# A change to a kernel

A Trainium2 kernel in raw Bass. Each change is traced through the code before it is run; then its result is given, and at the end why.

## The inputs

The reference program's inputs, by name, type and shape:

~~~text
x: float32 [16, 128, 128]
ctx_1024: float32 [16, 128, 128]
L0_xattn_Wq: float32 [128, 128]
L0_xattn_bq: float32 [128]
L0_xattn_Wk: float32 [128, 128]
L0_xattn_bk: float32 [128]
L0_xattn_Wv: float32 [128, 128]
L0_xattn_bv: float32 [128]
L0_xattn_Wo: float32 [128, 128]
L0_xattn_bo: float32 [128]
L0_ffn_Wr: float32 [128, 16]
L0_ffn_Wg: float32 [16, 128, 64]
L0_ffn_Wu: float32 [16, 128, 64]
L0_ffn_Wd: float32 [16, 64, 128]
L0_ffn_Sg: float32 [128, 128]
L0_ffn_Su: float32 [128, 128]
L0_ffn_Sd: float32 [128, 128]
~~~

## The kernel

This version passes the check below. Parts that the changes do not touch are left out, as marked.

~~~python
from contextlib import ExitStack
import numpy as np
import concourse.bass as bass
from concourse import mybir
F32 = mybir.dt.float32
F32R = mybir.dt.float32r
F16 = mybir.dt.float16
BF16 = mybir.dt.bfloat16
ALU = mybir.AluOpType
ACT = mybir.ActivationFunctionType
AX_X = mybir.AxisListType.X
P = 128
H, DH = 16, 8
HG = 4
NHG = H // HG
NB = 2
T = NB * P
E, FE = 16, 64
NCH = E * FE // P + 1
SHARED = NCH - 1
PAIRS = SHARED // 2
EPS = 1e-5
BIAS_A = 1000.0
BIAS_SCALE = 16384.0
SPLIT_SLOPES = 7
SMALL_SLOPES = 4
SROWS = 4 * DH
ZROWS = 96
AROWS = ZROWS + 2
def at_start(i):
    return isinstance(i, int) and i == 0
def slopes():
    hh = np.arange(1, H + 1, dtype=np.float32)
    return np.exp(-np.power(np.float32(5000.0), (hh - 1) / (H - 1) * np.float32(0.8))).astype(np.float32)
def constants():
    i = np.arange(P)
    dist = ((BIAS_A + np.abs(i[:, None] - i[None, :])) / BIAS_SCALE).astype(np.float16)
    return {"c_ident": np.eye(P, dtype=np.float32), "c_dist": dist}
def xattn_moe_kernel(nc, x, ctxT, wqkvoT, bqk, bv, bo, wgT, wuT, wd, wr, c_ident, c_dist, out):
    NG = x.shape[1] // NB
    m = slopes().astype(np.float64) * BIAS_SCALE
    m_hi = m.astype(np.float16)
    m_lo = (m - m_hi.astype(np.float64)).astype(np.float16)
    q_scale = float(1.0 / np.sqrt(np.float32(DH)))
    stack = ExitStack()
    with stack:
        def sb(name, shape, dt=F32):
            return stack.enter_context(nc.sbuf_tensor(name, shape, dt))
        def psum(name, shape):
            return stack.enter_context(nc.psum_tensor(name, shape, F32))
        def sem(name):
            return stack.enter_context(nc.semaphore(name))
        x_all = sb("x_all", [P, NG * NB, P])
# ... lines 54 to 56 left out
        bv_rep, bo_rep = sb("bv_rep", [P, P]), sb("bo_rep", [P, P])
        wg_sb, wu_sb, wd_sb = sb("wg_sb", [P, NCH, P]), sb("wu_sb", [P, NCH, P]), sb("wd_sb", [P, NCH, P])
        wr_sb = sb("wr_sb", [P, E])
# ... lines 60 to 62 left out
        ident, ident16 = sb("ident", [P, P]), sb("ident16", [P, P], F16)
        dist16 = sb("dist16", [P, P], F16)
        slope_hi = sb("slope_hi", [P, SPLIT_SLOPES, P], F16)
        slope_lo = sb("slope_lo", [P, SPLIT_SLOPES, P], F16)
        slope_small = sb("slope_small", [P, SMALL_SLOPES, P], BF16)
        neg_half, eps_sb = sb("neg_half", [P, NB]), sb("eps_sb", [P, NB])
        ctx_all = sb("ctx_all", [P, NG * T])
# ... lines 70 to 74 left out
        stacks_sb = sb("stacks_sb", [AROWS, H, 2, T], F16)
        qs, ks = stacks_sb[:, :, 0], stacks_sb[:, :, 1]
# ... lines 77 to 100 left out
        cw_dram = nc.dram_tensor("cw_dram", [NG, E, T], F32, kind="Internal").ap()
# ... lines 102 to 111 left out
        s_x, s_wqkvo, s_small, s_const, s_wexp = (sem(n) for n in ("s_x", "s_wqkvo", "s_small", "s_const", "s_wexp"))
        s_ctx, s_stack, s_cwd, s_crep, s_out = (sem(n) for n in ("s_ctx", "s_stack", "s_cwd", "s_crep", "s_out"))
        s_nm = [sem("s_nm0"), sem("s_nm1")]
        pool_setup, dve_setup, act_setup = sem("pool_setup"), sem("dve_setup"), sem("act_setup")
        xT_mm, qk_mm, v_mm, s_mm, nm_mm, st_mm, pv_mm, pvT_mm, aT_mm, o_mm, x2T_mm, lg_mm, cwT_mm, up_mm, dn_mm = (
            sem(n) for n in ("xT_mm", "qk_mm", "v_mm", "s_mm", "nm_mm", "st_mm", "pv_mm", "pvT_mm", "aT_mm", "o_mm",
                             "x2T_mm", "lg_mm", "cwT_mm", "up_mm", "dn_mm"))
# ... lines 119 to 121 left out
        st1_sb, mv1_sb, xn_sb, qklo_sb, v_sb, max_sb, nh_sb, ns_sb, rden_sb, attn_sb, x1_sb, st2_sb, mv2_sb, x2n_sb = (
            sem(n) for n in ("st1_sb", "mv1_sb", "xn_sb", "qklo_sb", "v_sb", "max_sb", "nh_sb", "ns_sb", "rden_sb",
                             "attn_sb", "x1_sb", "st2_sb", "mv2_sb", "x2n_sb"))
        x2lo_sb, lmax_sb, lsh_sb, route_sb, cw_sb, tg_sb, hid_sb, y_sb = (
            sem(n) for n in ("x2lo_sb", "lmax_sb", "lsh_sb", "route_sb", "cw_sb", "tg_sb", "hid_sb", "y_sb"))
        ve1_sb, rstd1_sb, xb_sb, ve2_sb, rstd2_sb, hc_sb, pairs_sb, ctx_sb = (
            sem(n) for n in ("ve1_sb", "rstd1_sb", "xb_sb", "ve2_sb", "rstd2_sb", "hc_sb", "pairs_sb", "ctx_sb"))
        own = sem("pool_own")
        stack_pads = sem("stack_pads")
        ROUTE = 6
        def run_steps(eng, step):
            step(0, 1, 2, 3)
            with eng.Fori(0, (NG - 4) // 2) as turn:
                for k in range(1, 3):
                    step(*(turn * 2 + (k + i) for i in range(4)))
            step(NG - 3, NG - 2, NG - 1, None)
            step(NG - 2, NG - 1, None, None)
            step(NG - 1, None, None, None)
        block = stack.enter_context(nc.Block())
        @block.sync
        def _(sp):
            def stacks(p):
                if not at_start(p):
                    sp.wait_ge(st_mm, 2 * NHG * p)
                sp.wait_ge(pairs_sb, 3 * p + 3)
                if at_start(p):
                    sp.wait_ge(stack_pads, 3)
                for t in range(4):
                    sp.dma_start(stacks_sb[DH * t:DH * (t + 1)].rearrange("d h k t -> d h (k t)"),
                                 qk_parts[:, t].rearrange("p k t -> p (k t)")).then_inc(s_stack, 16)
            def shift_rows(a, b):
                sp.wait_ge(nm_sb, 2 * a + b + 1)
                sp.dma_start(qs[ZROWS:AROWS, :, b * P:(b + 1) * P], nmT[:, b, :]).then_inc(s_nm[b], 16)
            def spread_weights(f):
                if not at_start(f):
                    sp.wait_ge(hc_sb, PAIRS * f)
                sp.wait_ge(cwT_sb, f + 1)
                sp.dma_start(cw_dram[f], cwT[:]).then_inc(s_cwd, 16)
                sp.wait_ge(s_cwd, 16 * f + 16)
                for odd in range(2):
                    src = bass.AP(cw_dram.tensor, f * (E * T) + odd * T, [[0, FE], [2 * T, E // 2], [1, T]])
                    sp.dma_start(crep[FE * odd:FE * (odd + 1), :, :], src).then_inc(s_crep, 16)
            def store(f):
                sp.wait_ge(y_sb, f + 1)
                sp.dma_start(out[:, bass.ds(f * NB, NB), :], x1_all[:, bass.ds(f * NB, NB), :]).then_inc(s_out, 16)
            def step(f, a, p, q):
                if a is not None:
                    shift_rows(a, 0)
                    shift_rows(a, 1)
                if f is not None:
                    spread_weights(f)
                if f is not None and not at_start(f):
                    store(f - 1)
                if p is not None:
                    stacks(p)
            sp.dma_start(x_all[:, 0:NB, :], x[:, 0:NB, :]).then_inc(s_x, 16)
            sp.dma_start(ident[:], c_ident).then_inc(s_const, 16)
            sp.dma_start(wT[:], wqkvoT).then_inc(s_wqkvo, 16)
            sp.dma_start(bqk_sb[:], bqk).then_inc(s_wqkvo, 16)
            sp.dma_start(ctx_all[:, 0:T], ctxT[:, 0:T]).then_inc(s_ctx, 16)
            sp.dma_start(dist16[:], c_dist).then_inc(s_const, 16)
            sp.dma_start(bv_rep[:], bass.AP(bv.tensor, 0, [[0, P], [1, P]])).then_inc(s_small, 16)
            sp.dma_start(bo_rep[:], bass.AP(bo.tensor, 0, [[0, P], [1, P]])).then_inc(s_small, 16)
            step(None, None, 0, 1)
            sp.wait_ge(s_x, 16)
            sp.dma_start(x_all[:, NB:, :], x[:, NB:, :]).then_inc(s_x, 16)
            sp.wait_ge(s_ctx, 16)
            sp.dma_start(ctx_all[:, T:], ctxT[:, T:]).then_inc(s_ctx, 16)
            sp.dma_start(wg_sb[:], wgT).then_inc(s_wexp, 16)
            sp.dma_start(wu_sb[:], wuT).then_inc(s_wexp, 16)
            sp.dma_start(wr_sb[:], wr).then_inc(s_wexp, 16)
            sp.dma_start(wd_sb[:], wd).then_inc(s_wexp, 16)
            step(None, 0, 1, 2)
            run_steps(sp, step)
            store(NG - 1)
            sp.wait_ge(s_out, 16 * NG)
        @block.tensor
        def _(pe):
            mm = nc.tensor.matmul
            def project_x(p):
                pe.wait_ge(xn_sb, p + 1)
                if at_start(p):
                    pe.wait_ge(s_const, 32)
                for b in range(NB):
                    last = nc.tensor.transpose(ps_xT[:, b * P:(b + 1) * P], xn[:, b, :], ident[:])
                last.then_inc(xT_mm, 1)
            def project_q(p):
                pe.wait_ge(xT_sb, p + 1)
                if at_start(p):
                    pe.wait_ge(dve_setup, 2)
                    pe.wait_ge(s_wqkvo, 32)
                mm(ps_qk[:, 0:T], wT[:, 0, :], xnT[:], start=True, stop=True)
            def project_k(p):
                if at_start(p):
                    pe.wait_ge(s_ctx, 16)
                elif isinstance(p, int) and p == 1:
                    pe.wait_ge(s_ctx, 32)
                mm(ps_qk[:, T:2 * T], wT[:, 1, :], ctx_all[:, bass.ds(p * T, T)], start=True, stop=True).then_inc(qk_mm, 1)
            def project_v(p):
                pe.wait_ge(ctx_sb, p + 1)
                if not at_start(p):
                    pe.wait_ge(max_sb, 2 * NHG * p)
                for b in range(NB):
                    last = mm(ps_v[:, b * P:(b + 1) * P], ctx_g[:, b * P:(b + 1) * P], wT[:, 2, :], start=True, stop=True)
                last.then_inc(v_mm, 1)
            def scores(a, b, g, p=None):
                bank, n = ps_s[g % 2], 2 * NHG * a + NHG * b + g
                if b == 0 and g == 0:
                    pe.wait_ge(s_stack, 64 * a + 64)
                    if p is not None:
                        pe.wait_ge(xT_sb, p + 1)
                    if at_start(a):
                        pe.wait_ge(own, 8)
                        pe.wait_ge(stack_pads, 3)
                elif b == 0 and g == 1:
                    pe.wait_ge(v_sb, a + 1)
                else:
                    pe.wait_ge(max_sb, n - 1)
                if g == 0:
                    mm(bank[:], dist16[:], slope_hi[:, 0:HG, :], start=True, stop=False, skip_group_check=True)
                for h in range(HG * g, HG * g + HG):
                    o = (h - HG * g) * P
                    last = mm(bank[:, o:o + P], qs[0:ZROWS, h, b * P:(b + 1) * P], ks[0:ZROWS, h, b * P:(b + 1) * P],
                              start=(g > 0), stop=True, skip_group_check=True)
                last.then_inc(s_mm, 1)
            def shift_T(a, b):
                pe.wait_ge(ns_sb, 2 * a + b + 1)
                if b == 1:
                    pe.wait_ge(nm_sb, 2 * a + 1)
                nc.tensor.transpose(ps_nm, nsplit[:, b, :, :].rearrange("p s h -> p (s h)"), ident16[:]).then_inc(nm_mm, 1)
            def scores_T(a, b, g, f=None, p=None):
                bank = ps_st[g % 2]
                if f is not None:
                    pe.wait_ge(lsh_sb, f + 1)
                if p is not None:
                    pe.wait_ge(qklo_sb, 2 * p + 2)
                if at_start(a) and b == 0:
# ... lines 259 to 299 left out
            def values_T(a, b):
                pe.wait_ge(pvev_sb, 2 * a + b + 1)
                for l in range(4):
                    last = nc.tensor.transpose(ps_pv[:, l * P:(l + 1) * P], pv_sb[:, l * P:(l + 1) * P], ident[:])
                last.then_inc(pvT_mm, 1)
            def attention_T(a, b, f):
                pe.wait_ge(attn_sb, 2 * a + b + 1)
                if not (at_start(a) and b == 0):
                    pe.wait_ge(x1_sb, 2 * a + b)
                if f is not None and not at_start(f):
                    pe.wait_ge(y_sb, f)
                nc.tensor.transpose(ps_aT, attn[:], ident[:]).then_inc(aT_mm, 1)
            def project_out(a, b):
                pe.wait_ge(aT_sb, 2 * a + b + 1)
                mm(ps_o, attnT[:], wT[:, 3, :], start=True, stop=True).then_inc(o_mm, 1)
            def expert_in_T(f):
                pe.wait_ge(x2n_sb, NB * f + NB)
                for b in range(NB):
                    last = nc.tensor.transpose(ps_x2T[:, b * P:(b + 1) * P], x2n[:, b, :], ident[:])
                last.then_inc(x2T_mm, 1)
            def router(f):
                for b in range(NB):
                    for n, (u, w) in enumerate(((x2_lo, wr_hi), (x2_hi, wr_lo), (x2_hi, wr_hi))):
                        last = mm(ps_lg[:, b * E:(b + 1) * E], u[:, b * P:(b + 1) * P], w[:], start=(n == 0), stop=(n == 2))
                last.then_inc(lg_mm, 1)
            def weights_T(f, a):
                pe.wait_ge(cw_sb, f + 1)
                if a is not None:
                    pe.wait_ge(nm_sb, 2 * a + 2)
                for b in range(NB):
                    last = nc.tensor.transpose(ps_cwT[:, b * P:(b + 1) * P], cw[:, b, :], ident[:])
                last.then_inc(cwT_mm, 1)
            def up(f, c):
                if c == 0:
                    pe.wait_ge(x2hi_sb, f + 1)
                    if at_start(f):
                        pe.wait_ge(act_setup, 3)
                        pe.wait_ge(dve_setup, 5)
                if not (at_start(f) and c < 2):
                    pe.wait_ge(hid_sb, NCH * f + max(c - 1, 0))
                gate_up = ((wg_hi, wg_lo), (wu_hi, wu_lo))
                for k, weights in enumerate(gate_up):
                    for n, w in enumerate(weights):
                        mm(ps_up[c % 2][:, k, :], w[:, c, :], x2_hi[:], start=(k == 0 and n == 0), stop=False,
                           skip_group_check=True)
                if c == 0:
                    pe.wait_ge(x2lo_sb, f + 1)
                for k, (hi, _) in enumerate(gate_up):
                    last = mm(ps_up[c % 2][:, k, :], hi[:, c, :], x2_lo[:], start=False, stop=True, skip_group_check=True)
                last.then_inc(up_mm, 1)
            def down(f, chunks, out_product=None):
                for c in chunks:
                    if c == 0:
                        if at_start(f):
                            pe.wait_ge(pool_setup, 1)
                        if out_product is not None:
                            pe.wait_ge(x1_sb, 2 * out_product + 2)
                    if c == SHARED:
                        pe.wait_ge(hid_sb, NCH * f + NCH)
                    elif c % 2 == 0:
                        pe.wait_ge(hc_sb, PAIRS * f + c // 2 + 1)
                    for b in range(NB):
                        last = mm(ps_dn[:, b * P:(b + 1) * P], hid[:, c, b * P:(b + 1) * P], wd_sb[:, c, :],
                                  start=(c == 0 and b == 0), stop=(c == SHARED), skip_group_check=True)
                    last.then_inc(dn_mm, 1)
            def step(f, a, p, q):
                fs, as_, ps, qs_ = f is not None, a is not None, p is not None, q is not None
                def late_down(*chunks):
                    if fs and not at_start(f): down(f - 1, chunks, f)
                if as_: scores(a, 0, 0, p)
                late_down(0)
# ... lines 371 to 375 left out
                if as_: scores(a, 0, 2)
                if fs: expert_in_T(f)
                if as_: scores(a, 0, 3)
                if fs: up(f, 0)
# ... lines 380 to 405 left out
                if as_:
# ... lines 407 to 410 left out
                    scores_T(a, 1, 2)
                if fs: up(f, 6)
                if as_:
                    scores_T(a, 1, 3)
                    attention_T(a, 0, f)
                if qs_: project_x(q)
                if fs: up(f, 7)
                if as_:
                    weigh_values(a, 1)
                    project_out(a, 0)
                if fs: up(f, 8)
                if as_: values_T(a, 1)
                if ps: project_v(p)
                if as_:
                    attention_T(a, 1, f)
                    project_out(a, 1)
            step(None, None, None, 0)
            step(None, None, 0, 1)
            step(None, 0, 1, 2)
            run_steps(pe, step)
            down(NG - 1, range(NCH))
        @block.scalar
        def _(act):
            fn = nc.scalar.activation
            def x_T(p):
                act.wait_ge(xT_mm, p + 1)
                fn(xnT[:], ps_xT, ACT.Copy).then_inc(xT_sb, 1)
            def qk_high(p):
                act.wait_ge(qk_mm, p + 1)
                if at_start(p):
                    act.wait_ge(dve_setup, 2)
                else:
                    act.wait_ge(s_stack, 64 * p)
                for k in range(2):
                    fn(qk_parts[:, 0, k, :], ps_qk[:, k * T:(k + 1) * T], ACT.Identity, bias=bqk_sb[:, k:k + 1]).then_inc(qkhi_sb, 1)
            def shift_copy(a, b):
                act.wait_ge(nm_mm, 2 * a + b + 1)
                if not at_start(a):
                    act.wait_ge(s_nm[b], 16 * a)
                fn(nmT[:, b, :], ps_nm, ACT.Copy).then_inc(nm_sb, 1)
            def exponential(a, b, g):
                act.wait_ge(st_mm, 2 * NHG * a + NHG * b + g + 1)
                if g == 0 and not at_start(a):
                    act.wait_ge(pv_mm, 2 * a + b - 1)
                fn(probs[:, b, g * HG * P:(g + 1) * HG * P], ps_st[g % 2][:], ACT.Exp).then_inc(exp_sb, 1)
            def values_copy(a, b):
                act.wait_ge(pv_mm, 2 * a + b + 1)
                if not (at_start(a) and b == 0):
                    act.wait_ge(pvT_mm, 2 * a + b)
                fn(pv_sb[:], ps_pv[:], ACT.Copy).then_inc(pvev_sb, 1)
            def attention_copy(a, b):
                act.wait_ge(aT_mm, 2 * a + b + 1)
                if not (at_start(a) and b == 0):
                    act.wait_ge(o_mm, 2 * a + b)
                fn(attnT[:], ps_aT, ACT.Copy).then_inc(aT_sb, 1)
            def x2_high(f):
                act.wait_ge(x2T_mm, f + 1)
                if not at_start(f):
                    act.wait_ge(up_mm, NCH * f)
                fn(x2_hi[:], ps_x2T, ACT.Copy).then_inc(x2hi_sb, 1)
            def router_exp(f):
                act.wait_ge(lsh_sb, f + 1)
                if not at_start(f):
                    act.wait_ge(route_sb, ROUTE * f)
                fn(le[:], lsh[:], ACT.Exp).then_inc(lexp_sb, 1)
            def weights_copy(f):
                act.wait_ge(cwT_mm, f + 1)
                if not at_start(f):
                    act.wait_ge(s_cwd, 16 * f)
                fn(cwT[:], ps_cwT, ACT.Copy).then_inc(cwT_sb, 1)
            def tanh(f, c):
                act.wait_ge(up_mm, NCH * f + c + 1)
                if not (at_start(f) and c < 2):
                    act.wait_ge(tg_sb, NCH * f + max(c - 1, 0))
                fn(th[:, c % 2, :], ps_up[c % 2][:, 0, :], ACT.Tanh, scale=0.5).then_inc(tanh_sb, 1)
            def step(f, a, p, q):
                fs, as_, ps, qs_ = f is not None, a is not None, p is not None, q is not None
                if fs: x2_high(f)
                if ps: qk_high(p)
                if fs:
                    tanh(f, 0)
                    tanh(f, 1)
                if as_: shift_copy(a, 0)
                if fs:
                    tanh(f, 2)
                    router_exp(f)
                    tanh(f, 3)
                if as_:
                    exponential(a, 0, 0)
                    shift_copy(a, 1)
                    exponential(a, 0, 1)
                if fs: tanh(f, 4)
                if as_: exponential(a, 0, 2)
                if fs: weights_copy(f)
                if as_: exponential(a, 0, 3)
                if fs: tanh(f, 5)
                if as_:
                    exponential(a, 1, 0)
                    values_copy(a, 0)
                    exponential(a, 1, 1)
                    exponential(a, 1, 2)
                    exponential(a, 1, 3)
                if fs: tanh(f, 6)
                if as_: attention_copy(a, 0)
                if qs_: x_T(q)
                if fs: tanh(f, 7)
                if as_: values_copy(a, 1)
                if fs: tanh(f, 8)
                if as_: attention_copy(a, 1)
            nc.scalar.preload_act_table(ACT.Exp)
            step(None, None, None, 0)
            step(None, None, 0, 1)
            act.wait_ge(s_wexp, 64)
            fn(wg_hi[:], wg_sb[:], ACT.Copy).then_inc(act_setup, 1)
            fn(wu_hi[:], wu_sb[:], ACT.Copy).then_inc(act_setup, 1)
            fn(wr_hi[:], wr_sb[:], ACT.Copy).then_inc(act_setup, 1)
            step(None, 0, 1, 2)
            run_steps(act, step)
        @block.vector
        def _(dve):
            v = nc.vector
            def carry_wait():
                v.memset(carrier[:], 0.0)
            def norm1_stats(p):
                if at_start(p):
                    dve.wait_ge(s_x, 16)
                elif isinstance(p, int) and p == 1:
                    dve.wait_ge(s_x, 32)
                for b in range(NB):
                    v.bn_stats(stats1[:, b, :], x_all[:, p * NB + b, :]).then_inc(st1_sb, 1)
            def norm1_mean(p):
                dve.wait_ge(st1_sb, NB * p + NB)
                if not at_start(p):
                    dve.wait_ge(ve1_sb, p)
                carry_wait()
                for b in range(NB):
                    v.bn_aggr(mv1[:, b, :], stats1[:, b, :]).then_inc(mv1_sb, 1)
            def norm1(p):
                dve.wait_ge(rstd1_sb, p + 1)
                dve.wait_ge(mv1_sb, NB * p + NB)
                if not at_start(p):
                    dve.wait_ge(xT_mm, p)
                for b in range(NB):
                    last = v.tensor_scalar(xn[:, b, :], x_all[:, p * NB + b, :], mv1[:, b, 0:1], rstd1[:, b:b + 1],
                                           ALU.subtract, ALU.mult)
                last.then_inc(xn_sb, 1)
            def qk_low(p, k):
                dve.wait_ge(qkhi_sb, 2 * p + 2)
                if not at_start(p):
                    dve.wait_ge(s_stack, 64 * p)
                v.scalar_tensor_tensor(out=qk_parts[:, 1, k, :], in0=ps_qk[:, k * T:(k + 1) * T], scalar=bqk_sb[:, k:k + 1],
                                       in1=qk_parts[:, 0, k, :], op0=ALU.add, op1=ALU.subtract).then_inc(qklo_sb, 1)
            def values(p):
                dve.wait_ge(v_mm, p + 1)
                if not at_start(p):
                    dve.wait_ge(pv_mm, 2 * p)
                for b in range(NB):
                    for r, (h0, n) in enumerate(((0, 3), (12, 1))):
                        w = n * DH
                        src = ps_v[:, b * P + h0 * DH:b * P + h0 * DH + 4 * w].rearrange("p (c w) -> p c w", c=4)
                        bias = bv_rep[:, h0 * DH:h0 * DH + 4 * w].rearrange("p (c w) -> p c w", c=4)
                        last = v.tensor_tensor(v_aug[:, b, r, :, 0:w], src, bias, ALU.add)
                last.then_inc(v_sb, 1)
            def row_max(a, b, g):
                dve.wait_ge(s_mm, 2 * NHG * a + NHG * b + g + 1)
                v.tensor_reduce(nmax[:, b, HG * g:HG * g + HG], ps_s[g % 2][:].rearrange("p (h j) -> p h j", h=HG), AX_X, ALU.max,
                                negate=True).then_inc(max_sb, 1)
            def max_high(a, b):
                dve.wait_ge(max_sb, 2 * NHG * a + NHG * (b + 1))
                v.tensor_copy(nsplit[:, b, 0, :], nmax[:, b, :]).then_inc(nh_sb, 1)
            def max_low(a, b):
                dve.wait_ge(nh_sb, 2 * a + b + 1)
                v.tensor_tensor(nsplit[:, b, 1, :], nmax[:, b, :], nsplit[:, b, 0, :], ALU.subtract).then_inc(ns_sb, 1)
            def row_sums(a, b):
                dve.wait_ge(pvT_mm, 2 * a + b + 1)
                row = ps_pv[:].ap[0]
                v.reciprocal(rden[:], bass.AP(ps_pv, 24, [list(row), [P, 4], [32, 4]])).then_inc(rden_sb, 1)
            def normalise(a, b):
                row = ps_pv[:].ap[0]
                dve.wait_ge(rden_sb, 2 * a + b + 1)
                if not (at_start(a) and b == 0):
                    dve.wait_ge(aT_mm, 2 * a + b)
                v.tensor_tensor(attn[:, 0:96].rearrange("p (c l d) -> p l c d", c=4, l=3),
                                bass.AP(ps_pv, 0, [list(row), [P + DH, 3], [32, 4], [1, DH]]),
                                rden[:, 0:3, :].unsqueeze(3).to_broadcast([P, 3, 4, DH]), ALU.mult)
                v.tensor_tensor(attn[:, 96:128].rearrange("p (c d) -> p c d", c=4),
                                bass.AP(ps_pv, 3 * P, [list(row), [32, 4], [1, DH]]),
                                rden[:, 3, :].unsqueeze(2).to_broadcast([P, 4, DH]), ALU.mult).then_inc(attn_sb, 1)
            def residual1(a, b):
                dve.wait_ge(o_mm, 2 * a + b + 1)
                dve.wait_ge(xb_sb, a + 1)
                v.tensor_tensor(x1_all[:, a * NB + b, :], ps_o, xb[:, b, :], ALU.add).then_inc(x1_sb, 1)
            def norm2_stats(a, b):
                dve.wait_ge(x1_sb, 2 * a + b + 1)
                carry_wait()
                v.bn_stats(stats2[:, b, :], x1_all[:, a * NB + b, :]).then_inc(st2_sb, 1)
            def norm2_mean(a, b):
                dve.wait_ge(st2_sb, 2 * a + b + 1)
                if not at_start(a):
                    dve.wait_ge(ve2_sb, 2 * a + b - 1)
                carry_wait()
                v.bn_aggr(mv2[:, b, :], stats2[:, b, :]).then_inc(mv2_sb, 1)
            def norm2(a, b):
                dve.wait_ge(rstd2_sb, 2 * a + b + 1)
                dve.wait_ge(mv2_sb, 2 * a + b + 1)
                if not at_start(a):
                    dve.wait_ge(x2T_mm, a)
                v.tensor_scalar(x2n[:, b, :], x1_all[:, a * NB + b, :], mv2[:, b, 0:1], rstd2[:, b:b + 1],
                                ALU.subtract, ALU.mult).then_inc(x2n_sb, 1)
            def x2_low(f):
                dve.wait_ge(x2hi_sb, f + 1)
                if not at_start(f):
                    dve.wait_ge(up_mm, NCH * f)
                v.tensor_tensor(x2_lo[:], ps_x2T, x2_hi[:].bitcast(F32), ALU.subtract).then_inc(x2lo_sb, 1)
            logits = ps_lg.rearrange("p (b e) -> p b e", b=NB)
            def router_max(f):
                dve.wait_ge(lg_mm, f + 1)
                v.tensor_reduce(lmax[:], logits, AX_X, ALU.max).then_inc(lmax_sb, 1)
            def router_shift(f):
                if not at_start(f):
                    dve.wait_ge(lexp_sb, f)
                dve.wait_ge(lmax_sb, f + 1)
                v.tensor_tensor(lsh[:], logits, lmax[:].unsqueeze(2).to_broadcast([P, NB, E]), ALU.subtract).then_inc(lsh_sb, 1)
            def route(f, i):
                if i == 0:
                    dve.wait_ge(lexp_sb, f + 1)
                else:
                    dve.wait_ge(route_sb, ROUTE * f + i)
                if i == 0:
                    last = v.tensor_reduce(lsum[:], le[:], AX_X, ALU.add)
                elif i == 1:
                    last = v.reciprocal(lrec[:], lsum[:])
                elif i == 2:
                    last = v.tensor_tensor(pr[:, :, 0:E], le[:], lrec[:].unsqueeze(2).to_broadcast([P, NB, E]), ALU.mult)
                elif i == 3:
                    carry_wait()
                    for b in range(NB):
                        last = v.max(top8[:, b, :], pr[:, b, 0:E])
                elif i == 4:
                    last = v.tensor_copy(drop8[:, :, 0:2], top8[:, :, 0:2])
                elif i == 5:
                    carry_wait()
                    for b in range(NB):
                        last = v.match_replace(rest[:, b, :], drop8[:, b, :], pr[:, b, :], 0.0)
                else:
                    if not at_start(f):
                        dve.wait_ge(cwT_mm, f)
                    v.tensor_tensor(cw[:], pr[:, :, 0:E], rest[:, :, 0:E], ALU.subtract).then_inc(cw_sb, 1)
                    return
                last.then_inc(route_sb, 1)
            def gate(f, c):
                dve.wait_ge(tanh_sb, NCH * f + c + 1)
                v.scalar_tensor_tensor(out=tg[:, c % 2, :], in0=th[:, c % 2, :], scalar=1.0, in1=ps_up[c % 2][:, 0, :],
                                       op0=ALU.add, op1=ALU.mult).then_inc(tg_sb, 1)
            def hidden(f, c):
                dve.wait_ge(tg_sb, NCH * f + c + 1)
                v.tensor_tensor(hid[:, c, :], tg[:, c % 2, :], ps_up[c % 2][:, 1, :], ALU.mult).then_inc(hid_sb, 1)
            def residual2(f):
                dve.wait_ge(dn_mm, NCH * f + NCH)
                x1 = x1_all[:, bass.ds(f * NB, NB), :]
                v.tensor_tensor(x1, ps_dn.rearrange("p (b d) -> p b d", b=NB), x1, ALU.add).then_inc(y_sb, 1)
            def step(f, a, p, q):
                fs, as_, ps, qs_ = f is not None, a is not None, p is not None, q is not None
                if as_: row_max(a, 0, 0)
# ... lines 675 to 723 left out
                if fs:
                    gate(f, 6)
                    hidden(f, 6)
                if fs: gate(f, 7)
                if as_: residual1(a, 0)
                if fs: hidden(f, 7)
                if as_:
                    norm2_stats(a, 0)
# ... lines 732 to 734 left out
                if ps: values(p)
                if as_:
                    norm2(a, 0)
                    residual1(a, 1)
                    norm2_stats(a, 1)
                    norm2_mean(a, 1)
                if fs:
                    gate(f, 8)
                    hidden(f, 8)
            v.memset(stacks_sb[0:ZROWS, 0:H // 2].bitcast(F32), 0.0).then_inc(stack_pads, 1)
            v.memset(stacks_sb[0:ZROWS, H // 2:].bitcast(F32), 0.0).then_inc(stack_pads, 1)
            v.memset(ks[ZROWS:AROWS, :, :], 1.0).then_inc(stack_pads, 1)
            dve.wait_ge(s_wqkvo, 32)
            v.tensor_scalar(wT[:, 0, :], wT[:, 0, :], q_scale, None, ALU.mult).then_inc(dve_setup, 1)
            v.tensor_scalar(bqk_sb[:, 0:1], bqk_sb[:, 0:1], q_scale, None, ALU.mult).then_inc(dve_setup, 1)
            step(None, None, None, 0)
            step(None, None, 0, 1)
            dve.wait_ge(act_setup, 3)
            v.tensor_tensor(wg_lo[:], wg_sb[:], wg_hi[:].bitcast(F32), ALU.subtract).then_inc(dve_setup, 1)
            v.tensor_tensor(wu_lo[:], wu_sb[:], wu_hi[:].bitcast(F32), ALU.subtract).then_inc(dve_setup, 1)
            v.tensor_tensor(wr_lo[:], wr_sb[:], wr_hi[:].bitcast(F32), ALU.subtract).then_inc(dve_setup, 1)
            step(None, 0, 1, 2)
            run_steps(dve, step)
            residual2(NG - 1)
        @block.gpsimd
        def _(pool):
            g = nc.gpsimd
            def carry_wait(place):
                g.tensor_tensor(pool_carrier[:, place:place + 1], neg_half[:, 0:1], neg_half[:, 0:1], ALU.add)
            def inverse_deviation1(q):
                pool.wait_ge(mv1_sb, NB * q + NB)
                g.tensor_tensor(ve1[:], mv1[:, :, 1], eps_sb[:], ALU.add).then_inc(ve1_sb, 1)
                pool.wait_ge(ve1_sb, q + 1)
                if not at_start(q):
                    pool.wait_ge(xn_sb, q)
                g.tensor_tensor(rstd1[:], ve1[:], neg_half[:], ALU.pow).then_inc(rstd1_sb, 1)
            def inverse_deviation2(a, b):
                pool.wait_ge(mv2_sb, 2 * a + b + 1)
                g.tensor_tensor(ve2[:, b:b + 1], mv2[:, b, 1:2], eps_sb[:, b:b + 1], ALU.add).then_inc(ve2_sb, 1)
                pool.wait_ge(ve2_sb, 2 * a + b + 1)
                if not at_start(a):
                    pool.wait_ge(x2n_sb, 2 * a + b - 1)
                g.tensor_tensor(rstd2[:, b:b + 1], ve2[:, b:b + 1], neg_half[:, b:b + 1], ALU.pow).then_inc(rstd2_sb, 1)
            def add_bo(a):
                if at_start(a):
                    pool.wait_ge(s_small, 32)
                    pool.wait_ge(s_x, 32)
                else:
                    pool.wait_ge(x1_sb, 2 * a)
                for b in range(NB):
                    last = g.tensor_tensor(xb[:, b, :], x_all[:, a * NB + b, :], bo_rep[:], ALU.add)
                last.then_inc(xb_sb, 1)
            def copy_ctx(p):
                if at_start(p):
                    pool.wait_ge(s_ctx, 16)
                else:
                    if isinstance(p, int) and p == 1:
                        pool.wait_ge(s_ctx, 32)
                    pool.wait_ge(v_mm, p)
                carry_wait(0)
                g.tensor_copy(ctx_g[:], ctx_all[:, bass.ds(p * T, T)]).then_inc(ctx_sb, 1)
            def pair_parts(p):
                pool.wait_ge(qkhi_sb, 2 * p + 2)
                pool.wait_ge(qklo_sb, 2 * p + 2)
                if not at_start(p):
                    pool.wait_ge(s_stack, 64 * p)
                carry_wait(1)
                g.tensor_copy(qk_parts[:, 2:4, 1, :], qk_parts[:, 0:2, 1, :]).then_inc(pairs_sb, 1)
                for i in range(2):
                    g.tensor_copy(qk_parts[:, 2 + i, 0, :], qk_parts[:, 1 - i, 0, :]).then_inc(pairs_sb, 1)
            def weigh_experts(f, pair):
                if pair == 0:
                    pool.wait_ge(s_crep, 32 * f + 32)
                pool.wait_ge(hid_sb, NCH * f + 2 * pair + 2)
                h2, c2 = hid[:, 2 * pair:2 * pair + 2, :], crep[:, 2 * pair:2 * pair + 2, :]
                g.tensor_tensor(h2, h2, c2, ALU.mult).then_inc(hc_sb, 1)
            def step(f, a, p, q):
                if f is not None and not at_start(f):
                    for pair in range(1, PAIRS):
                        weigh_experts(f - 1, pair)
                if p is not None:
                    pair_parts(p)
                if q is not None:
                    inverse_deviation1(q)
                if a is not None:
                    add_bo(a)
                if p is not None:
                    copy_ctx(p)
                if a is not None:
                    inverse_deviation2(a, 0)
                if f is not None:
                    weigh_experts(f, 0)
                if a is not None:
                    inverse_deviation2(a, 1)
            g.memset(neg_half[:], -0.5).then_inc(own, 1)
            g.memset(eps_sb[:], EPS).then_inc(own, 1)
            g.memset(v_aug[:], 1.0).then_inc(own, 1)
            g.memset(pr[:, :, E:], -1.0).then_inc(own, 1)
            g.memset(drop8[:], -1.0).then_inc(own, 1)
            pool.wait_ge(own, 5)
            g.memset(v_aug[:, :, 1, :, DH:3 * DH], 0.0).then_inc(own, 1)
            pool.wait_ge(s_const, 32)
            g.tensor_copy(ident16[:], ident[:]).then_inc(own, 1)
            pool.wait_ge(own, 7)
            step(None, None, None, 0)
            step(None, None, 0, 1)
            for h in range(SPLIT_SLOPES):
                g.tensor_scalar(slope_hi[:, h, :], ident[:], float(m_hi[h]), None, ALU.mult)
            for h in range(SPLIT_SLOPES):
                g.tensor_scalar(slope_lo[:, h, :], ident[:], float(m_lo[h]), None, ALU.mult)
            for j in range(SMALL_SLOPES):
                last = g.tensor_scalar(slope_small[:, j, :], ident[:], float(m[SPLIT_SLOPES + j]), None, ALU.mult)
            last.then_inc(own, 1)
            pool.wait_ge(s_wexp, 64)
            g.tensor_scalar(wd_sb[:], wd_sb[:], 0.5, None, ALU.mult).then_inc(pool_setup, 1)
            step(None, 0, 1, 2)
            run_steps(pool, step)
            for pair in range(1, PAIRS):
                weigh_experts(NG - 1, pair)
def kernel(x, ctx_1024, L0_xattn_Wq, L0_xattn_bq, L0_xattn_Wk, L0_xattn_bk, L0_xattn_Wv, L0_xattn_bv, L0_xattn_Wo,
           L0_xattn_bo, L0_ffn_Wr, L0_ffn_Wg, L0_ffn_Wu, L0_ffn_Wd, L0_ffn_Sg, L0_ffn_Su, L0_ffn_Sd):
    import numpy as np
    import concourse.bacc as bacc
    from concourse.bass_utils import run_bass_kernel_spmd
    def rows(a):
        return np.ascontiguousarray(a)
    def by_dim(w):
        return np.asarray(w).reshape(H, DH, -1).transpose(2, 1, 0).reshape(P, P)
    x, ctx = np.asarray(x), np.asarray(ctx_1024)
    B = x.shape[0]
    arrays = {
        "x": rows(x.transpose(1, 0, 2)),
        "ctxT": rows(ctx.transpose(2, 0, 1).reshape(P, B * P)),
        "wqkvoT": rows(np.stack([by_dim(L0_xattn_Wq), by_dim(L0_xattn_Wk), np.asarray(L0_xattn_Wv).T,
                                 np.asarray(L0_xattn_Wo).T], axis=1)),
        "bqk": rows(np.stack([np.asarray(b).reshape(H, DH).T.reshape(P) for b in (L0_xattn_bq, L0_xattn_bk)], axis=1)),
        "bv": rows(L0_xattn_bv), "bo": rows(L0_xattn_bo),
        "wgT": rows(np.concatenate([np.asarray(L0_ffn_Wg).transpose(1, 0, 2).reshape(P, E * FE), np.asarray(L0_ffn_Sg)],
                                   axis=1).reshape(P, NCH, P)),
        "wuT": rows(np.concatenate([np.asarray(L0_ffn_Wu).transpose(1, 0, 2).reshape(P, E * FE), np.asarray(L0_ffn_Su)],
                                   axis=1).reshape(P, NCH, P)),
        "wd": rows(np.concatenate([np.asarray(L0_ffn_Wd).reshape(E * FE, P), np.asarray(L0_ffn_Sd)],
                                  axis=0).reshape(NCH, P, P).transpose(1, 0, 2)),
        "wr": rows(L0_ffn_Wr),
        **constants(),
    }
    nc = bacc.Bacc("TRN2", target_bir_lowering=False, num_devices=1)
    aps = {n: nc.dram_tensor(f"in_{n}", a.shape, mybir.dt.from_np(a.dtype), kind="ExternalInput").ap()
           for n, a in arrays.items()}
    out = nc.dram_tensor("out_y", (P, B, P), F32, kind="ExternalOutput").ap()
    xattn_moe_kernel(nc, out=out, **aps)
    r = run_bass_kernel_spmd(nc, [{f"in_{n}": a for n, a in arrays.items()}], core_ids=[0])
    return r.results[0]["out_y"].transpose(1, 0, 2)
~~~

## The check

Each version is built for the chip and then run in the instruction-level simulator with its race detector on. The run must end, and the outputs must be finite and agree with the reference within bounds. A version can fail by a data race, a semaphore race, a deadlock, NaN or inf, wrong values, a read of memory that it has not written, or a refusal by the build. The simulator fills memory that was never written with NaN and refuses most reads of bytes that still belong to an earlier tile. The race detector takes semaphore waits and drains, with what follows from them, as order. Queue order serves between TensorE's matmuls and transposes, except in the row-tile case below; on another engine it does not order a compute instruction's write after an earlier compute instruction's read, whatever the distance. It also counts as data races, when nothing orders them, two engines on one PSUM bank and 32-partition quadrant, reads included; two matmuls from different row tiles of one tiling mode into one bank and quadrant; and two Pool instructions in which different Q7 cores both read or both write the same 16 partitions, the cores being counted from each operand's start partition. A wait on an engine's compute instruction covers its earlier compute instructions. Most reads of SBUF or PSUM bytes last written under another tensor's name are refused, padding included.

## Change 1, to the kernel above

~~~diff
--- before.py
+++ after.py
@@ -136,7 +136,6 @@
                     step(*(turn * 2 + (k + i) for i in range(4)))
             step(NG - 3, NG - 2, NG - 1, None)
             step(NG - 2, NG - 1, None, None)
-            step(NG - 1, None, None, None)
         block = stack.enter_context(nc.Block())
         @block.sync
         def _(sp):
@@ -144,8 +143,6 @@
                 if not at_start(p):
                     sp.wait_ge(st_mm, 2 * NHG * p)
                 sp.wait_ge(pairs_sb, 3 * p + 3)
-                if at_start(p):
-                    sp.wait_ge(stack_pads, 3)
                 for t in range(4):
                     sp.dma_start(stacks_sb[DH * t:DH * (t + 1)].rearrange("d h k t -> d h (k t)"),
                                  qk_parts[:, t].rearrange("p k t -> p (k t)")).then_inc(s_stack, 16)
@@ -174,25 +171,20 @@
                     store(f - 1)
                 if p is not None:
                     stacks(p)
-            sp.dma_start(x_all[:, 0:NB, :], x[:, 0:NB, :]).then_inc(s_x, 16)
+            sp.dma_start(x_all[:, 0:2 * NB, :], x[:, 0:2 * NB, :]).then_inc(s_x, 16)
             sp.dma_start(ident[:], c_ident).then_inc(s_const, 16)
             sp.dma_start(wT[:], wqkvoT).then_inc(s_wqkvo, 16)
             sp.dma_start(bqk_sb[:], bqk).then_inc(s_wqkvo, 16)
-            sp.dma_start(ctx_all[:, 0:T], ctxT[:, 0:T]).then_inc(s_ctx, 16)
+            sp.dma_start(ctx_all[:, 0:2 * T], ctxT[:, 0:2 * T]).then_inc(s_ctx, 16)
             sp.dma_start(dist16[:], c_dist).then_inc(s_const, 16)
             sp.dma_start(bv_rep[:], bass.AP(bv.tensor, 0, [[0, P], [1, P]])).then_inc(s_small, 16)
             sp.dma_start(bo_rep[:], bass.AP(bo.tensor, 0, [[0, P], [1, P]])).then_inc(s_small, 16)
+            step(None, None, None, 0)
             step(None, None, 0, 1)
-            sp.wait_ge(s_x, 16)
-            sp.dma_start(x_all[:, NB:, :], x[:, NB:, :]).then_inc(s_x, 16)
-            sp.wait_ge(s_ctx, 16)
-            sp.dma_start(ctx_all[:, T:], ctxT[:, T:]).then_inc(s_ctx, 16)
-            sp.dma_start(wg_sb[:], wgT).then_inc(s_wexp, 16)
-            sp.dma_start(wu_sb[:], wuT).then_inc(s_wexp, 16)
-            sp.dma_start(wr_sb[:], wr).then_inc(s_wexp, 16)
-            sp.dma_start(wd_sb[:], wd).then_inc(s_wexp, 16)
             step(None, 0, 1, 2)
             run_steps(sp, step)
+            spread_weights(NG - 1)
+            store(NG - 2)
             store(NG - 1)
             sp.wait_ge(s_out, 16 * NG)
         @block.tensor
@@ -214,7 +206,7 @@
             def project_k(p):
                 if at_start(p):
                     pe.wait_ge(s_ctx, 16)
-                elif isinstance(p, int) and p == 1:
+                elif isinstance(p, int) and p == 2:
                     pe.wait_ge(s_ctx, 32)
                 mm(ps_qk[:, T:2 * T], wT[:, 1, :], ctx_all[:, bass.ds(p * T, T)], start=True, stop=True).then_inc(qk_mm, 1)
             def project_v(p):
@@ -231,8 +223,9 @@
                     if p is not None:
                         pe.wait_ge(xT_sb, p + 1)
                     if at_start(a):
+                        pe.wait_ge(act_setup, 1)
                         pe.wait_ge(own, 8)
-                        pe.wait_ge(stack_pads, 3)
+                        pe.wait_ge(stack_pads, 2)
                 elif b == 0 and g == 1:
                     pe.wait_ge(v_sb, a + 1)
                 else:
@@ -333,7 +326,7 @@
                 if c == 0:
                     pe.wait_ge(x2hi_sb, f + 1)
                     if at_start(f):
-                        pe.wait_ge(act_setup, 3)
+                        pe.wait_ge(act_setup, 4)
                         pe.wait_ge(dve_setup, 5)
                 if not (at_start(f) and c < 2):
                     pe.wait_ge(hid_sb, NCH * f + max(c - 1, 0))
@@ -352,6 +345,8 @@
                     if c == 0:
                         if at_start(f):
                             pe.wait_ge(pool_setup, 1)
+                        elif out_product is None:
+                            pe.wait_ge(y_sb, f)
                         if out_product is not None:
                             pe.wait_ge(x1_sb, 2 * out_product + 2)
                     if c == SHARED:
@@ -428,7 +423,25 @@
             step(None, None, 0, 1)
             step(None, 0, 1, 2)
             run_steps(pe, step)
-            down(NG - 1, range(NCH))
+            f = NG - 1
+            down(f - 1, (0, 1), f)
+            expert_in_T(f)
+            up(f, 0)
+            router(f)
+            down(f - 1, (2, 3))
+            up(f, 1)
+            up(f, 2)
+            down(f - 1, (4, 5))
+            weights_T(f, None)
+            up(f, 3)
+            down(f - 1, (6, 7, 8))
+            up(f, 4)
+            up(f, 5)
+            up(f, 6)
+            up(f, 7)
+            down(f, (0, 1))
+            up(f, 8)
+            down(f, range(2, NCH))
         @block.scalar
         def _(act):
             fn = nc.scalar.activation
@@ -518,6 +531,22 @@
                 if fs: tanh(f, 8)
                 if as_: attention_copy(a, 1)
             nc.scalar.preload_act_table(ACT.Exp)
+            act.wait_ge(s_x, 16)
+            act.wait_ge(s_ctx, 16)
+            act.dma_start(x_all[:, 2 * NB:, :], x[:, 2 * NB:, :]).then_inc(s_x, 16)
+            act.dma_start(ctx_all[:, 2 * T:], ctxT[:, 2 * T:]).then_inc(s_ctx, 16)
+            act.dma_start(wg_sb[:], wgT).then_inc(s_wexp, 16)
+            act.dma_start(wu_sb[:], wuT).then_inc(s_wexp, 16)
+            act.dma_start(wr_sb[:], wr).then_inc(s_wexp, 16)
+            act.dma_start(wd_sb[:], wd).then_inc(s_wexp, 16)
+            act.wait_ge(s_const, 32)
+            for h in range(SPLIT_SLOPES):
+                fn(slope_hi[:, h, :], ident[:], ACT.Copy, scale=float(m_hi[h]))
+            for h in range(SPLIT_SLOPES):
+                fn(slope_lo[:, h, :], ident[:], ACT.Copy, scale=float(m_lo[h]))
+            for j in range(SMALL_SLOPES):
+                last = fn(slope_small[:, j, :], ident[:], ACT.Copy, scale=float(m[SPLIT_SLOPES + j]))
+            last.then_inc(act_setup, 1)
             step(None, None, None, 0)
             step(None, None, 0, 1)
             act.wait_ge(s_wexp, 64)
@@ -526,6 +555,15 @@
             fn(wr_hi[:], wr_sb[:], ACT.Copy).then_inc(act_setup, 1)
             step(None, 0, 1, 2)
             run_steps(act, step)
+            f = NG - 1
+            x2_high(f)
+            tanh(f, 0)
+            router_exp(f)
+            tanh(f, 1)
+            tanh(f, 2)
+            weights_copy(f)
+            for c in range(3, NCH):
+                tanh(f, c)
         @block.vector
         def _(dve):
             v = nc.vector
@@ -534,7 +572,7 @@
             def norm1_stats(p):
                 if at_start(p):
                     dve.wait_ge(s_x, 16)
-                elif isinstance(p, int) and p == 1:
+                elif isinstance(p, int) and p == 2:
                     dve.wait_ge(s_x, 32)
                 for b in range(NB):
                     v.bn_stats(stats1[:, b, :], x_all[:, p * NB + b, :]).then_inc(st1_sb, 1)
@@ -741,21 +779,35 @@
                 if fs:
                     gate(f, 8)
                     hidden(f, 8)
-            v.memset(stacks_sb[0:ZROWS, 0:H // 2].bitcast(F32), 0.0).then_inc(stack_pads, 1)
-            v.memset(stacks_sb[0:ZROWS, H // 2:].bitcast(F32), 0.0).then_inc(stack_pads, 1)
-            v.memset(ks[ZROWS:AROWS, :, :], 1.0).then_inc(stack_pads, 1)
             dve.wait_ge(s_wqkvo, 32)
             v.tensor_scalar(wT[:, 0, :], wT[:, 0, :], q_scale, None, ALU.mult).then_inc(dve_setup, 1)
             v.tensor_scalar(bqk_sb[:, 0:1], bqk_sb[:, 0:1], q_scale, None, ALU.mult).then_inc(dve_setup, 1)
             step(None, None, None, 0)
+            v.memset(stacks_sb[2 * SROWS:ZROWS].bitcast(F32), 0.0).then_inc(stack_pads, 1)
+            v.memset(ks[ZROWS:AROWS], 1.0).then_inc(stack_pads, 1)
             step(None, None, 0, 1)
-            dve.wait_ge(act_setup, 3)
+            dve.wait_ge(act_setup, 4)
             v.tensor_tensor(wg_lo[:], wg_sb[:], wg_hi[:].bitcast(F32), ALU.subtract).then_inc(dve_setup, 1)
             v.tensor_tensor(wu_lo[:], wu_sb[:], wu_hi[:].bitcast(F32), ALU.subtract).then_inc(dve_setup, 1)
             v.tensor_tensor(wr_lo[:], wr_sb[:], wr_hi[:].bitcast(F32), ALU.subtract).then_inc(dve_setup, 1)
             step(None, 0, 1, 2)
             run_steps(dve, step)
-            residual2(NG - 1)
+            f = NG - 1
+            norm2(f, 1)
+            x2_low(f)
+            gate(f, 0)
+            router_max(f)
+            hidden(f, 0)
+            router_shift(f)
+            gate(f, 1)
+            hidden(f, 1)
+            for i in range(ROUTE + 1):
+                route(f, i)
+            for c in range(2, NCH):
+                gate(f, c)
+                hidden(f, c)
+                if c == 4: residual2(f - 1)
+            residual2(f)
         @block.gpsimd
         def _(pool):
             g = nc.gpsimd
@@ -778,8 +830,10 @@
             def add_bo(a):
                 if at_start(a):
                     pool.wait_ge(s_small, 32)
-                    pool.wait_ge(s_x, 32)
+                    pool.wait_ge(s_x, 16)
                 else:
+                    if isinstance(a, int) and a == 2:
+                        pool.wait_ge(s_x, 32)
                     pool.wait_ge(x1_sb, 2 * a)
                 for b in range(NB):
                     last = g.tensor_tensor(xb[:, b, :], x_all[:, a * NB + b, :], bo_rep[:], ALU.add)
@@ -788,7 +842,7 @@
                 if at_start(p):
                     pool.wait_ge(s_ctx, 16)
                 else:
-                    if isinstance(p, int) and p == 1:
+                    if isinstance(p, int) and p == 2:
                         pool.wait_ge(s_ctx, 32)
                     pool.wait_ge(v_mm, p)
                 carry_wait(0)
@@ -833,23 +887,21 @@
             g.memset(drop8[:], -1.0).then_inc(own, 1)
             pool.wait_ge(own, 5)
             g.memset(v_aug[:, :, 1, :, DH:3 * DH], 0.0).then_inc(own, 1)
+            pool.wait_ge(own, 6)
+            g.memset(stacks_sb[SROWS:2 * SROWS].bitcast(F32), 0.0).then_inc(own, 1)
+            pool.wait_ge(own, 7)
             pool.wait_ge(s_const, 32)
             g.tensor_copy(ident16[:], ident[:]).then_inc(own, 1)
-            pool.wait_ge(own, 7)
+            pool.wait_ge(own, 8)
             step(None, None, None, 0)
             step(None, None, 0, 1)
-            for h in range(SPLIT_SLOPES):
-                g.tensor_scalar(slope_hi[:, h, :], ident[:], float(m_hi[h]), None, ALU.mult)
-            for h in range(SPLIT_SLOPES):
-                g.tensor_scalar(slope_lo[:, h, :], ident[:], float(m_lo[h]), None, ALU.mult)
-            for j in range(SMALL_SLOPES):
-                last = g.tensor_scalar(slope_small[:, j, :], ident[:], float(m[SPLIT_SLOPES + j]), None, ALU.mult)
-            last.then_inc(own, 1)
             pool.wait_ge(s_wexp, 64)
             g.tensor_scalar(wd_sb[:], wd_sb[:], 0.5, None, ALU.mult).then_inc(pool_setup, 1)
             step(None, 0, 1, 2)
             run_steps(pool, step)
             for pair in range(1, PAIRS):
+                weigh_experts(NG - 2, pair)
+            for pair in range(PAIRS):
                 weigh_experts(NG - 1, pair)
 def kernel(x, ctx_1024, L0_xattn_Wq, L0_xattn_bq, L0_xattn_Wk, L0_xattn_bk, L0_xattn_Wv, L0_xattn_bv, L0_xattn_Wo,
            L0_xattn_bo, L0_ffn_Wr, L0_ffn_Wg, L0_ffn_Wu, L0_ffn_Wd, L0_ffn_Sg, L0_ffn_Su, L0_ffn_Sd):
~~~

### Trace

1. Hunks in order.
 - run_steps: drops the last `step(NG - 1, None, None, None)`; each engine writes its own tail.
 - SP: `stack_pads` wait dropped; first x and ctx loads doubled; second loads and the `s_wexp` loads leave SP; tail is spread/store/store.
 - PE: `s_ctx` 32 moves to p == 2; scores waits `act_setup` 1, `own` 8, `stack_pads` 2; up waits `act_setup` 4; down gains a `y_sb` wait; hand-ordered tail.
 - ACT: issues six loads, builds the slopes, has a tail.
 - DVE: pads shrink to rows 64:96 and 96:98; `act_setup` 4; tail.
 - Pool: pad rows 32:64; `own` renumbered; slopes gone; waits moved; tail.

2. Are rows 0:96 of `stacks_sb` all written before scores? SROWS = 4*8 = 32. The four DMAs of `stacks` write rows 8t to 8t+8 over all of h, k and t, so 0:32. Pool writes `stacks_sb[SROWS:2 * SROWS]`, 32:64. DVE writes `stacks_sb[2 * SROWS:ZROWS]`, 64:96, and the ones of ks at 96:98. PE waits `s_stack` 64, `own` 8 and `stack_pads` 2. The pieces are disjoint, so dropping SP's wait leaves no overlap between DMA and memset.

3. Counts of `own`: five memsets give 5, the v_aug zeros 6, the stack rows 7, `ident16` 8. The old eighth increment came from the slopes, so 8 now has another meaning, but the slopes carry `act_setup` 1. The Pool memset starts at partition 32, so its cores are counted from there and differ from those of memsets at partition 0. `pool.wait_ge(own, 6)` stands before it and `pool.wait_ge(own, 7)` after it; no Pool neighbour overlaps it.

4. Operands: stacks_sb is fp16 with T = 256, so the F32 bitcast gives 128 words per inner row; starts 32, 64 and 96 are quadrant starts. The slopes are `fn(slope_hi[:, h, :], ident[:], ACT.Copy, scale=float(m_hi[h]))`: fp32 SBUF in, 16-bit SBUF out, with an immediate scale. The Trainium skill (ScalarE: Activation LUTs) gives func(scale*in + bias), so the diagonal holds the value the Pool multiply gave. `ident` is covered by `act.wait_ge(s_const, 32)`, the total of both const DMAs. PE reads all three slope tensors after `act_setup` 1, which the last of the 18 writes raises.

5. `act_setup` then goes to 2, 3 and 4 with wg_hi, wu_hi and wr_hi. Both printed waits became 4. `dve_setup` still ends at 5.

6. Can `s_x` or `s_ctx` be met by the wrong DMA? ACT waits 16 on both before issuing the second loads, so 16 means the first and 32 both. The four `s_wexp` loads are waited on only at 64. The first load covers blocks 0 to 3, so norm1_stats(1), copy_ctx(1), project_k(1) and add_bo(1) need only 16.

7. Is the 32 wait emitted for index 2? norm1_stats(2) comes from `step(None, 0, 1, 2)` and copy_ctx(2) from `step(0, 1, 2, 3)`, both plain ints; project_k's call is left out, but either way index 2 first occurs in those explicit calls. add_bo(2) differs: a = 2 first comes in the loop as `turn * 2 + 2`, not an int here, where NG is 8, so `isinstance(a, int) and a == 2` emits nothing. Does Pool then read x_all blocks 4 and 5 unordered?

8. It still executes `pool.wait_ge(x1_sb, 2 * a)`, value 4. The fourth increment is residual1(1, 1) in DVE's step(0, 1, 2, 3). DVE passed `s_x` 32 for norm1_stats(2) a step earlier; that call's place is left out, yet `inverse_deviation1(2)` on Pool also waits `mv1_sb` 6, which needs those statistics. Both chains carry the DMA's completion to Pool, closing this.

9. Tail, PE: down(f-1,0,1), expert_in_T, up0, router, down 2,3, up1, up2, down 4,5, weights_T, up3, down 6,7,8, up4 to up7, down(f,0,1), up8, the rest. Does hidden(f,c) overwrite hid before down(f-1,c) has read it? hidden needs tg, tanh and then `up_mm` of chunk c. Every down(f-1,c) precedes up(f,c): 2 and 3 before up2, 4 and 5 before up4, 6 to 8 before up6. `up_mm` therefore covers the reads.

10. ps_up reuse: up(f,c) waits `hid_sb` NCH*f + c - 1, hence hidden(c-2) is finished; for c = 0 and 1 all of f-1 is. The same chain orders reuse of th and tg, including DVE writes after its own earlier reads.

11. ps_dn: the first group's down(f-1,0) waits `x1_sb` 2f+2. Its reader residual2(f-1) waits `dn_mm` NCH*f and raises `y_sb` to f. down(f,(0,1)) takes the new branch `pe.wait_ge(y_sb, f)`, so its start comes after the read.

12. Other banks: the allocation is left out. expert_in_T waits `x2n_sb` 2f+2, from norm2(f,1), which follows gate and hidden 8 of f-1, row_max and residual1 on DVE; ACT's copies and exponentials are consumed on the way there. The router follows up0, which waited `x2lo_sb`, so ps_x2T is read by then. weights_T drops the `nm_sb` wait, but the shift copies of NG-1 preceded the last attention. Whether ps_cwT shares a bank with ps_dn cannot be told; nothing printed points to it.

13. Deadlock by hand. ACT: x2_high, tanh0, router_exp, tanh1, tanh2, weights_copy, tanh3 onward. DVE: x2_low, gate0, router_max, hidden0, router_shift, gate1, hidden1, route, gate2. router_exp needs router_shift, which needs only up0, tanh0 and the router. tanh2 needs gate0 and up2; up2 needs hidden0. weights_T needs route, whose inputs precede. residual2(f-1), after hidden4, needs down 8 of f-1, issued before up4. down(f,0) needs hc from Pool, crep from SP, cwT from ACT, and hidden 0 and 1; none waits on up8. Pool does pairs 1 to 3 of NG-2 and then all of NG-1, as SP's `hc_sb` PAIRS*f requires. No cycle.

14. SP's tail keeps spread_weights, store(NG-2), store(NG-1). residual2(f) rewrites x1_all after norm2(f,1) read it, ordered through x2n, PE and `dn_mm`.

15. Weighing: no printed line gives a fault. The riskiest new access is add_bo(2), closed by `pool.wait_ge(x1_sb, 2 * a)`; next is the down(f,0) restart, closed by the `y_sb` wait. The remaining doubt is the unseen PSUM layout under the new tail order. The forecast is a pass.

Verdict before the run: it passes the check (chance of passing: 82 in 100).

### Result

The version failed with a data race.

~~~text
RaceCondition: Single-core race (core 0)
READ(bv_rep) without proper synchronization with prior op WRITE(bv_rep) that updates s_small to 16, but this READ only waited on s_small >= 0. The prior op is SDMA packets on HWDGE queue of SP (qSPDynamicHW) engines 0,1,2,3,4,5,6,7,8,9,10,11,12,13,14,15 (#6 on engine 0).
Prior Instruction I-58 :  SP DMACopy out=[dt.float32@bv_rep_set:[[128, 128], [1, 128]]] in=[dt.float32@in_bv_set:[[0, 128], [1, 128]]] queue=qSPDynamicHW mode=Copy oob_is_err=True cce_op=AluOpType.bypass single_packet=False ant_dge_precooked=True  update:S[s_small]+=16
Current Instruction I-2632 : DVE TensorTensor wait:S[v_mm]>=1 out=[dt.float32@v_aug_set:[[512, 128], [32, 4], [1, 24]]] in=[dt.float32@ps_s1_set:[[512, 128], [1, 96]], dt.float32@bv_rep_set:[[128, 128], [1, 96]]] op=AluOpType.add 
~~~

## Trying a fix

The message names the DVE read of `bv_rep` in `values(0)`, with `v_mm` >= 1, against SP's load I-58, which raises `s_small` to 16; the read waited on `s_small` >= 0. `project_v(0)` rests on `ctx_sb`, and no printed link carries `s_small` to DVE. Before the change `norm1_stats(1)` waited `s_x` 32, whose second load stood behind `bv_rep` on SP's queue, so its completion likely covered the bias. Moving that load to ACT and the wait to `p == 2` removed this cover. DVE needs a wait of its own before the first bias read. It must be 32, because the `bv_rep` and `bo_rep` loads share `s_small` and can finish mixed. Of the other first loads, `bo_rep`, `ident`, `dist16`, `wT` and `bqk_sb` keep waits for full totals.

~~~diff
--- before.py
+++ after.py
@@ -601,4 +601,6 @@
             def values(p):
                 dve.wait_ge(v_mm, p + 1)
+                if at_start(p):
+                    dve.wait_ge(s_small, 32)
                 if not at_start(p):
                     dve.wait_ge(pv_mm, 2 * p)
~~~

The wait for 32 counts both `s_small` loads, so the bias has landed before `values(0)`, and later calls follow it on DVE. SP issues both loads before any wait of its own, so no cycle arises, and no semaphore total moves. The remaining risk is a second fault hidden behind this early stop, above all a PSUM bank shared in the reordered tail, whose allocation is left out. A pass is more likely than not. Chance of passing: 77 in 100.

The patched version passed the check.

The pass confirms that `dve.wait_ge(s_small, 32)` cures the race and that no second fault was hidden behind it; the patched version was not run on a chip. The moved loads and the new tail stay. Waiting for 32 also takes in `bo_rep`, since the two loads share the semaphore. The cause's "no printed link carries `s_small` to DVE" is too wide: `dve.wait_ge(xb_sb, a + 1)` carries it, but after `values(0)`.

## Why change 1 failed

The try found the cause, and the cover that it calls likely can be followed in the printed lines of the passing kernel: `norm1_stats(1)`, `st1_sb` 4, `mv1_sb` 4, `inverse_deviation1(1)`, `copy_ctx(0)`, `ctx_sb` 1, `project_v(0)`. The Trainium skill (DMA: Bandwidth & Descriptors) gives the rule: an engine's semaphore write lands after its earlier writes, and only the full count shows that all data landed. On a chip the read is equally unordered and could take stale bytes.

The trace in hindsight. Step 6 went wrong. It says that "norm1_stats(1), copy_ctx(1), project_k(1) and add_bo(1) need only 16". That holds for x and ctx, but assumes that the old wait of 32 ordered nothing else. No step visited `values` or `bv_rep`; step 1 did not list `s_small`.

The printed code showed it. Searching for `s_small` gives the two DMAs and one wait, `pool.wait_ge(s_small, 32)`. In Pool's `step(None, None, 0, 1)`, a is None, so `add_bo` does not run before `copy_ctx(0)`.

Step 15 repeats the error: its "no printed line gives a fault" is false, and its doubt went to the PSUM layout, where the run of the patched version showed no fault. The counts in steps 3 to 5 and the chain in step 8 hold.

To carry over. When a DMA moves to another queue or a wait on its semaphore is lowered, list the earlier DMAs of the old queue whose readers relied on that later completion, and check that each such reader is still ordered after its own DMA, by a wait for the full count of that DMA's semaphore, by a chain from such a wait on another engine, or by another later completion that still covers it.
